# A change to a kernel

A Trainium2 kernel in Tile for eight cores. Each change is traced through the code before it is run; then its result is given, and at the end why.

## The inputs

From the reference program:

~~~python
kernel_name = 'mk_vit_tower_cls_d2_tok_img768_r4_572872'
~~~

The reference program's inputs, by name, type and shape, before any split over the cores:

~~~text
x: bfloat16 [32, 3, 112, 112]
cls_tok: bfloat16 [1, 1, 192]
L0_tok_W: bfloat16 [192, 768]
L0_attn_V_w: bfloat16 [16, 192]
L0_attn_U_w: bfloat16 [192, 16]
L0_attn_E1_w: bfloat16 [64, 192]
L0_attn_E1_b: bfloat16 [64]
L0_attn_E2_w: bfloat16 [3, 64]
L0_attn_E2_b: bfloat16 [3]
L0_attn_a_base: bfloat16 [192]
L0_attn_a_delta: bfloat16 [192]
L0_attn_C_w: bfloat16 [192, 192]
L0_attn_G_w: bfloat16 [192, 192]
L0_attn_G_b: bfloat16 [192]
L0_ffn_Wg: bfloat16 [192, 8]
L0_ffn_W1: bfloat16 [8, 192, 768]
L0_ffn_b1: bfloat16 [8, 768]
L0_ffn_W2: bfloat16 [8, 768, 192]
L0_ffn_b2: bfloat16 [8, 192]
L1_attn_Wqr: bfloat16 [192, 192]
L1_attn_Wqi: bfloat16 [192, 192]
L1_attn_Wkr: bfloat16 [192, 192]
L1_attn_Wki: bfloat16 [192, 192]
L1_attn_Wv: bfloat16 [192, 192]
L1_ffn_enc_w: bfloat16 [192, 64]
L1_ffn_enc_b: bfloat16 [64]
L1_ffn_sw_w: bfloat16 [64, 8]
L1_ffn_sw_b: bfloat16 [8]
L1_ffn_w1: bfloat16 [8, 192, 64]
L1_ffn_b1: bfloat16 [8, 64]
L1_ffn_w2: bfloat16 [8, 64, 192]
L1_ffn_b2: bfloat16 [8, 192]
~~~

## The kernel

This version passes the check below.

~~~python
import concourse.bass as bass
from concourse import mybir
AF = mybir.ActivationFunctionType
OP = mybir.AluOpType
AX = mybir.AxisListType
F32 = mybir.dt.float32
BF = mybir.dt.bfloat16
EPS = 1e-5
BIG = 1e30
def input_shard_spec():
    return {"x": (("core_a", "core_b", "hbm"), None, None, None)}
def kernel(tc, ins, outs):
    nc = tc.nc
    out = outs[0]
    V, A, G, T = nc.vector, nc.scalar, nc.gpsimd, nc.tensor
    with (
        tc.sbuf_pool(name="const", bufs=1) as cp,
        tc.sbuf_pool(name="work", bufs=2) as wp,
        tc.tile_pool(name="psa", bufs=2, space=bass.MemoryType.PSUM) as psa,
        tc.tile_pool(name="pst", bufs=2, space=bass.MemoryType.PSUM) as pst,
        tc.tile_pool(name="psb", bufs=4, space=bass.MemoryType.PSUM) as psb,
        tc.manual_schedule(),
    ):
        def ct(shape, dt, name):
            return cp.tile(shape, dt, name=name)
        A.preload_act_table_set("gelu_and_others")
        x = ins["x"]
        dma = nc.sync.dma_start
        xr0 = [ct([84, 8, 7, 16], BF, f"xr0{i}") for i in range(2)]
        for i in range(2):
            dma(
                out=xr0[i][:].rearrange("p y n w -> p (y n w)"),
                in_=x[:, :, :, :].rearrange("b c (n h y) w -> h (b c n) (y w)", h=2, y=8)[i],
            )
        wt = ct([96, 2, 768], BF, "wt")
        dma(out=wt[:], in_=ins["L0_tok_W"][:, :].rearrange("(k p) h -> p k h", p=96))
        zz = ct([128, 256], BF, "zz")
        V.memset(zz[:], 0.0)
        ident = ct([128, 128], BF, "ident")
        G.memset(ident[:], 0.0)
        G.affine_select(out=ident[:], in_=ident[:], pattern=[[-1, 128]], compare_op=OP.not_equal, fill=1.0, base=0, channel_multiplier=1)
        xT0 = ct([128, 2, 3, 4, 64], BF, "xT0")
        V.memset(xT0[:, :, :, :, 0:1].rearrange("p h c b o -> p (h c b) o"), 0.0)
        V.memset(xT0[:, :, :, :, 50:64].rearrange("p h c b o -> p (h c b) o"), 0.0)
        rv = ct([4, 96], BF, "rv")
        e1T = ct([97, 2, 128], BF, "e1T")
        V.memset(e1T[:, :, 64:128], 0.0)
        cls = ct([1, 192], BF, "cls")
        dma(out=cls[:], in_=ins["cls_tok"][0])
        e1 = ct([64, 192], BF, "e1")
        dma(out=e1[:], in_=ins["L0_attn_E1_w"][:, :])
        uu_ = ct([96, 2, 16], BF, "uu_")
        dma(out=uu_[:], in_=ins["L0_attn_U_w"][:, :].rearrange("(k p) r -> p k r", p=96))
        vw = ct([16, 192], BF, "vw")
        dma(out=vw[:], in_=ins["L0_attn_V_w"][:, :])
        dma(out=rv[0:2, :], in_=ins["L0_attn_a_base"][:].rearrange("(k p) -> k p", p=96))
        dma(out=rv[2:4, :], in_=ins["L0_attn_a_delta"][:].rearrange("(k p) -> k p", p=96))
        dma(out=e1T[96:97, 0, 0:64], in_=ins["L0_attn_E1_b"][:].rearrange("(o p) -> o p", o=1))
        e2 = ct([3, 65], BF, "e2")
        gwT = ct([97, 2, 192], BF, "gwT")
        G.dma_start(out=e2[:, 0:64], in_=ins["L0_attn_E2_w"][:, :])
        G.dma_start(out=e2[:, 64:65], in_=ins["L0_attn_E2_b"][:].rearrange("(p o) -> p o", o=1))
        G.dma_start(out=gwT[96:97, 0, :], in_=ins["L0_attn_G_b"][:].rearrange("(o p) -> o p", o=1))
        def load_sq(name):
            t = ct([96, 2, 192], BF, "n_" + name)
            dma(out=t[:], in_=ins[name][:, :].rearrange("(k p) h -> p k h", p=96))
            return t
        gw = load_sq("L0_attn_G_w")
        cw = load_sq("L0_attn_C_w")
        wg = ct([96, 2, 8], BF, "wg")
        dma(out=wg[:], in_=ins["L0_ffn_Wg"][:, :].rearrange("(k p) e -> p k e", p=96))
        wqr = load_sq("L1_attn_Wqr")
        wqi = load_sq("L1_attn_Wqi")
        wkr = load_sq("L1_attn_Wkr")
        wki = load_sq("L1_attn_Wki")
        wv = load_sq("L1_attn_Wv")
        b2m = ct([128, 192], BF, "b2m")
        G.memset(b2m[:], 0.0)
        w1 = ct([97, 8, 2, 768], BF, "w1")
        w2 = ct([128, 8, 6, 192], BF, "w2")
        dma(out=w1[96:97, :, 0, :], in_=ins["L0_ffn_b1"][:, :].rearrange("(o e) h -> o e h", o=1))
        for e in range(0, 8, 2):
            for ee in (e, e + 1):
                dma(out=w1[0:96, ee], in_=ins["L0_ffn_W1"][ee].rearrange("(k p) h -> p k h", p=96))
                if ee == 0:
                    dma(out=b2m[0:8, :], in_=ins["L0_ffn_b2"][:, :])
            dma(
                out=w2[:, e : e + 2].rearrange("p e j c -> p e (j c)"),
                in_=ins["L0_ffn_W2"][e : e + 2].rearrange("e (p j) c -> p e (j c)", j=6),
            )
        enc = ct([97, 2, 128], BF, "enc")
        sww = ct([128, 8], BF, "sww")
        encT = ct([128, 2, 98], BF, "encT")
        def load_router():
            G.memset(enc[:], 0.0)
            G.memset(sww[:], 0.0)
            G.memset(encT[64:128], 0.0)
            G.memset(encT[64:65, 0, 96:97], 1.0)
            dma = G.dma_start
            dma(out=enc[0:96, :, 0:64], in_=ins["L1_ffn_enc_w"][:, :].rearrange("(k p) r -> p k r", p=96))
            dma(out=enc[96:97, 0, 0:64], in_=ins["L1_ffn_enc_b"][:].rearrange("(o p) -> o p", o=1))
            dma(out=sww[0:64, :], in_=ins["L1_ffn_sw_w"][:, :])
            dma(out=sww[64:65, :], in_=ins["L1_ffn_sw_b"][:].rearrange("(o p) -> o p", o=1))
        w1s = ct([97, 2, 512], BF, "w1s")
        for k in range(2):
            dma(
                out=w1s[0:96, k].rearrange("p (e r) -> p e r", e=8),
                in_=ins["L1_ffn_w1"][:, 96 * k : 96 * k + 96, :].rearrange("e p r -> p e r"),
            )
        def load_b1s():
            G.dma_start(out=w1s[96:97, 0, :], in_=ins["L1_ffn_b1"][:, :].rearrange("(o e) r -> o (e r)", o=1))
        w2s = ct([128, 4, 192], BF, "w2s")
        dma(
            out=w2s[:].rearrange("p j c -> p (j c)"),
            in_=ins["L1_ffn_w2"][:, :, :].rearrange("e r c -> (e r) c").rearrange("(p j) c -> p (j c)", j=4),
        )
        b2s = ct([128, 192], BF, "b2s")
        G.memset(b2s[:], 0.0)
        dma(out=b2s[0:8, :], in_=ins["L1_ffn_b2"][:, :])
        cls1h = ct([1, 128], BF, "cls1h")
        V.memset(cls1h[:], 0.0)
        V.memset(cls1h[:, 0:128:64], 1.0)
        mhalf = ct([128, 2], F32, "mhalf")
        V.memset(mhalf[:, 0:1], -0.5)
        V.memset(mhalf[:, 1:2], 0.5)
        sts = [ct([128, 9], F32, f"st{i}") for i in range(4)]
        for st_ in sts:
            V.memset(st_[:, 6:8], 0.0)
            V.memset(st_[:, 8:9], 192 * EPS)
        st_n = [0]
        lams, hEs, hTs, Ps, vaugs = [], [], [], [], []
        xTs = {}
        for g in range(2):
            xTs["x1T", g] = ct([97, 2, 128], BF, f"x1T{g}")
            V.memset(xTs["x1T", g][96:97, 0, :], 1.0)
            lam = ct([96, 2, 2, 64], F32, f"lam{g}")
            V.memset(lam[:], 0.0)
            lams.append(lam)
            hE = ct([65, 100], BF, f"hE{g}")
            V.memset(hE[64:65, :], 1.0)
            hEs.append(hE)
        sel3 = ct([3, 192], BF, "sel3")
        G.memset(sel3[:], 1.0)
        G.affine_select(out=sel3[:], in_=sel3[:], pattern=[[1, 192]], compare_op=OP.is_ge, fill=0.0, base=0, channel_multiplier=-64)
        G.affine_select(out=sel3[:], in_=sel3[:], pattern=[[-1, 192]], compare_op=OP.is_ge, fill=0.0, base=63, channel_multiplier=64)
        load_router()
        for i in range(8):
            hT = ct([128, 3, 2, 64], BF, f"hT{i}")
            hTs.append(hT)
        selE = ct([128, 128], BF, "selE")
        qs = [ct([128, 3, 2, 64], BF, f"q{g}") for g in range(2)]
        gTs = [ct([128, 4, 2, 64], BF, f"g4{g}") for g in range(2)]
        gbs = [ct([128, 128], BF, f"gb{g}") for g in range(2)]
        nss = [ct([128, 128], BF, f"ns{g}") for g in range(2)]
        def ones_rows(names):
            for nm in names:
                for g in range(2):
                    xTs[nm, g] = ct([97, 2, 128], BF, f"{nm}{g}")
                    G.memset(xTs[nm, g][96:97, 0, :], 1.0)
        x4c = [ct([128, 97], BF, f"x4c{k}") for k in range(2)]
        x2Ts = [[ct([97 - k, 128], BF, f"x2T{g}{k}") for k in range(2)] for g in range(2)]
        def mid_consts():
            for g in range(2):
                G.memset(gbs[g][:], 0.0)
            for hT in hTs:
                G.memset(hT[:, :, :, 50:64], 0.0)
        def late_consts():
            for g in range(2):
                G.memset(nss[g][:], 0.0)
                G.memset(qs[g][:, :, :, 50:64].rearrange("p j b t -> p (j b) t"), 0.0)
                G.memset(gTs[g][:, :, :, 50:64].rearrange("p j b t -> p (j b) t"), 0.0)
            ones_rows(("x4T",))
            G.memset(x4c[1][:, 96:97], 0.0)
            load_b1s()
            G.memset(selE[:], -BIG)
            G.affine_select(out=selE[:], in_=selE[:], pattern=[[1, 128]], compare_op=OP.is_ge, fill=0.0, base=0, channel_multiplier=-16)
            G.affine_select(out=selE[:], in_=selE[:], pattern=[[-1, 128]], compare_op=OP.is_ge, fill=0.0, base=15, channel_multiplier=16)
            for g in range(2):
                P = ct([128, 6, 2, 64], BF, f"P{g}")
                G.memset(P[:, :, :, 50:64].rearrange("p i s t -> p (i s) t"), 0.0)
                Ps.append(P)
                va = ct([128, 2, 6, 2, 17], BF, f"va{g}")
                G.memset(va[:], 0.0)
                G.memset(va[0:64, :, :, 0, 16:17], 1.0)
                G.memset(va[64:128, :, :, 1, 16:17], 1.0)
                vaugs.append(va)
        def warm(ap, n):
            for _ in range(n):
                T.matmul(ap, zz[:, 0:128], zz[:, 0 : ap.shape[-1]], start=True, stop=True)
        def ps_t(shape, dt=BF):
            return pst.tile(shape, dt, tag="t", name="pt")
        def ps_a(shape):
            return psa.tile(shape, F32, tag="a", name="pa")
        def ps_b():
            return psb.tile([128, 512], F32, tag="b", name="pb")
        wu = ps_b()
        warm(wu[:, 0:256], 12)
        xr1 = [ct([84, 7, 8, 16], BF, f"xr1{i}") for i in range(2)]
        for i in range(2):
            for eng, n0, n1 in ((V.tensor_copy, 0, 5), (A.copy, 5, 7)):
                eng(out=xr1[i][:, n0:n1], in_=xr0[i][:, :, n0:n1].rearrange("p y n w -> p n y w"))
        wtT = ct([128, 2, 3, 192], BF, "wtT")
        wps = [psb.tile([128, 1024], BF, tag="b", name="wps") for _ in range(2)]
        for half in range(2):
            pt = ps_t([128, 7, 84])
            for n in range(7):
                T.transpose(pt[:, n], xr1[half][:, n].rearrange("p y w -> p (y w)"), ident[0:84, 0:84])
            for c in range(3):
                (A.copy if half == 0 else V.tensor_copy)(
                    out=xT0[:, half, c, :, 1:50].rearrange("p b (n m) -> p m b n", m=7),
                    in_=pt[:].rearrange("p m (b c n) -> p c m b n", b=4, c=3)[:, c],
                )
        for half in range(2):
            for c in range(3):
                for k in range(2):
                    o = 384 * half + c
                    T.transpose(wps[half][:, 192 * c + 96 * k : 192 * c + 96 * k + 96], wt[:, k, o : o + 382 : 3], ident[0:96, 0:96])
            (A.copy if half == 0 else V.tensor_copy)(
                out=wtT[:, half], in_=wps[half][:, 0:576].rearrange("p (c d) -> p c d", c=3)
            )
        def embed(g):
            ph = ps_a([128, 192])
            T.matmul(ph[:], cls1h[:], cls[:], start=True, stop=False)
            for half in range(2):
                for c in range(3):
                    lhsT = xT0[:, half, c, 2 * g : 2 * g + 2].rearrange("p b s -> p (b s)")
                    T.matmul(ph[:], lhsT, wtT[:, half, c], start=False, stop=(half == 1 and c == 2))
            return ph
        def ln_moments(src):
            st = sts[st_n[0] % 4]
            st_n[0] += 1
            V.bn_stats(out=st[:, 0:6], in_=src)
            return st
        def ln_rstd(st, act=False):
            mv = wp.tile([128, 2], F32, tag="mv", name="mv", bufs=4)
            V.bn_aggr(out=mv[:], in_=st[:])
            rs = wp.tile([128, 1], F32, tag="rs", name="rs", bufs=4)
            if act:
                A.activation(rs[:], mv[:, 1:2], AF.Ln)
                A.activation(rs[:], rs[:], AF.Exp, scale=-0.5)
                return mv, rs
            G.tensor_tensor(out=rs[:], in0=mv[:, 1:2], in1=mhalf[:, 0:1], op=OP.pow)
            return mv, rs
        def ln_stats(src, act=False):
            return ln_rstd(ln_moments(src), act)
        def ln_apply(src, st, eng=None):
            mv, rs = st
            xn = wp.tile([128, 192], BF, tag="xn", name="xn", bufs=4)
            (eng or V).tensor_scalar(xn[:], src, mv[:, 0:1], rs[:], op0=OP.subtract, op1=OP.mult)
            return xn
        def used(xT):
            return xT.rearrange("p (b t) -> p b t", b=2)[:, :, 0:50]
        def to_feat(xn, g, name, eng):
            if (name, g) not in xTs:
                xTs[name, g] = ct([97, 2, 128], BF, f"{name}{g}")
            xT = xTs[name, g]
            p = ps_t([96, 2, 128])
            for k in range(2):
                T.transpose(p[:, k], xn[:, 96 * k : 96 * k + 96], ident[:])
            eng(out=xT[0:96], in_=p[:])
            return xT
        def settle(g, ph):
            h = ct([128, 192], F32, f"h1{g}")
            A.copy(out=h[:], in_=ph[:])
            return h
        ph0 = embed(0)
        st0 = ln_stats(ph0[:])
        ph0 = settle(0, ph0)
        rvT = ct([96, 4], F32, "rvT")
        pt = ps_t([96, 6])
        T.transpose(pt[:, 0:4], rv[:], ident[0:4, 0:4])
        A.copy(out=rvT[:], in_=pt[:, 0:4])
        pt = ps_t([96, 2, 64])
        for k in range(2):
            T.transpose(pt[:, k], e1[:, 96 * k : 96 * k + 96], ident[0:64, 0:64])
        A.copy(out=e1T[0:96, :, 0:64], in_=pt[:])
        ph1 = embed(1)
        uT = ct([16, 192], BF, "uT")
        pt = ps_t([16, 192])
        for k in range(2):
            T.transpose(pt[:, 96 * k : 96 * k + 96], uu_[:, k], ident[0:96, 0:96])
        A.copy(out=uT[:], in_=pt[:])
        td = ct([96, 2], F32, "td")
        A.activation(td[:], rvT[:, 2:4], AF.Tanh)
        pe2 = ps_t([65, 192], F32)
        T.matmul(pe2[:], e2[:], sel3[:], start=True, stop=True)
        e2T = ct([65, 192], BF, "e2T")
        A.copy(out=e2T[:], in_=pe2[:])
        pe2 = ps_b()
        warm(pe2[:, 0:256], 1)
        vuT = ct([96, 2, 192], BF, "vuT")
        for k in range(2):
            T.matmul(pe2[0:96, 192 * k : 192 * k + 192], vw[:, 96 * k : 96 * k + 96], uT[:], start=True, stop=True)
        A.copy(out=vuT[:], in_=pe2[0:96, 0:384].rearrange("p (k c) -> p k c", k=2))
        def transpose_sq(src, pool=None):
            if pool is None:
                p = ps_t([96, 2, 192])
            elif pool == 2:
                p = psa.tile([96, 2, 192], BF, tag="a", name="pw")
            else:
                p = psb.tile([96, 2, 192], BF, tag="b", name="pw")
            for k in range(2):
                for m in range(2):
                    T.transpose(p[:, k, 96 * m : 96 * m + 96], src[:, m, 96 * k : 96 * k + 96], ident[0:96, 0:96])
            return p
        cwT = ct([96, 2, 192], BF, "cwT")
        sc_l = ct([96, 2], F32, "sc_l")
        bi_l = ct([96, 2], F32, "bi_l")
        wqa = ct([96, 2, 12, 2, 16], BF, "wqa")
        wka = ct([96, 2, 12, 2, 16], BF, "wka")
        wkb = ct([96, 2, 12, 2, 16], BF, "wkb")
        wva = ct([96, 2, 2, 96], BF, "wva")
        wfold = ct([97, 2, 8], BF, "wfold")
        def prep_k(src, ra, rb, sign, pool, eng):
            p = transpose_sq(src, pool)
            ps_ = p[:].rearrange("p k (h d) -> p (k h) d", d=16)
            yield
            V.tensor_copy(out=wka[:].rearrange("p k h r d -> p (k h) r d")[:, :, ra], in_=ps_)
            yield
            eng(wkb[:].rearrange("p k h r d -> p (k h) r d")[:, :, rb], ps_, sign)
            yield
        def prep_qkv(i):
            def view(p):
                return p[:].rearrange("p k (h d) -> p (k h) d", d=16)
            def dst(t, ri):
                return t[:].rearrange("p k h r d -> p (k h) r d")[:, :, ri, :]
            if i == 0:
                A.copy(out=dst(wqa, 0), in_=view(transpose_sq(wqr, 2)))
            elif i == 4:
                p = transpose_sq(wqi)
                return lambda: A.copy(out=dst(wqa, 1), in_=view(p))
            else:
                p = transpose_sq(wv)
                for k in range(2):
                    for s_ in range(2):
                        A.copy(
                            out=wva[:, k, s_].rearrange("p (a j d) -> p a j d", a=2, j=3),
                            in_=p[:, k].rearrange("p (j a s d) -> p s a j d", j=3, a=2, s=2)[:, s_],
                        )
        def prep_router():
            p = ps_t([128, 2, 98])
            T.transpose(p[:, 0, 0:97], enc[0:97, 0], ident[0:97, 0:97])
            T.transpose(p[:, 1, 0:96], enc[0:96, 1], ident[0:96, 0:96])
            A.copy(out=encT[0:64, 0, 0:97], in_=p[0:64, 0, 0:97])
            A.copy(out=encT[0:64, 1, 0:96], in_=p[0:64, 1, 0:96])
            yield
            pm = ps_t([97, 2, 8], F32)
            T.matmul(pm[:, 0], encT[:, 0, 0:97], sww[:], start=True, stop=True)
            T.matmul(pm[0:96, 1], encT[:, 1, 0:96], sww[:], start=True, stop=True)
            A.copy(out=wfold[0:97, 0], in_=pm[0:97, 0])
            A.copy(out=wfold[0:96, 1], in_=pm[0:96, 1])
            yield
        set6_after = []
        last_exp = {}
        def l0(g, ph, st):
            st = st or ln_stats(ph[:])
            xn = ln_apply(ph[:], st)
            yield
            xT = xTs["x1T", g]
            p = ps_t([96, 2, 128])
            for k in range(2):
                T.transpose(p[:, k], xn[:, 96 * k : 96 * k + 96], ident[:])
            yield
            r1 = ct([128, 192], F32, f"r1{g}")
            V.tensor_tensor(out=r1[:], in0=ph[:], in1=xn[:], op=OP.add)
            V.tensor_copy(out=xT[0:96], in_=p[:])
            yield
            pe = ps_t([128, 128], F32)
            warm(pe[:], 3 if g == 0 else 0)
            for k in range(2):
                T.matmul(pe[:, 0:100], e1T[0 : 97 - k, k], used(xT[0 : 97 - k, k]), start=(k == 0), stop=(k == 1))
            hE = hEs[g]
            A.activation(hE[0:64, :], pe[0:64, 0:100], AF.Gelu)
            pbu = ps_b()
            pz = ps_b()
            for m in range(2):
                for k in range(2):
                    T.matmul(pbu[0:96, 128 * m : 128 * m + 128], vuT[:, k, 96 * m : 96 * m + 96], xT[0:96, k], start=(k == 0), stop=(k == 1))
            yield
            warm(pz[:, 0:256], 2 if g == 0 else 0)
            for m in range(2):
                T.matmul(pz[0:96, 100 * m : 100 * m + 100], e2T[:, 96 * m : 96 * m + 96], hE[:], start=True, stop=True)
            tz = wp.tile([96, 2, 100], F32, tag="tz", name="tz")
            for m in range(2):
                A.activation(tz[:, m], pz[0:96, 100 * m : 100 * m + 100], AF.Tanh, scale=0.5)
            tl = wp.tile([96, 2, 100], F32, tag="tl", name="tl")
            for m in range(2):
                A.activation(tl[:, m], tz[:, m], AF.Tanh, bias=bi_l[:, m : m + 1], scale=sc_l[:, m : m + 1])
            yield
            pg = ps_a([128, 256])
            T.matmul(pg[:, 0:192], xT[0:97, 0], gwT[0:97, 0], start=True, stop=False)
            T.matmul(pg[:, 0:192], xT[0:96, 1], gwT[0:96, 1], start=False, stop=True)
            tg = wp.tile([128, 192], F32, tag="tg", name="tg")
            A.activation(tg[:], pg[:, 0:192], AF.Tanh, scale=0.5)
            yield
            lam = lams[g]
            S = wp.tile([96, 2, 128], BF, tag="S", name="S")
            for m in range(2):
                V.tensor_scalar(
                    lam[:, m, :, 1:50], tl[:, m].rearrange("p (b t) -> p b t", b=2)[:, :, 1:50],
                    0.5, 0.5, op0=OP.mult, op1=OP.add,
                )
            yield
            for m in range(2):
                V.tensor_tensor_scan(
                    out=S[:, m], data0=lam[:, m].rearrange("p b t -> p (b t)"),
                    data1=pbu[0:96, 128 * m : 128 * m + 128], initial=0.0, op0=OP.mult, op1=OP.add,
                )
                yield
            py = ps_a([128, 256])
            for k in range(2):
                T.matmul(py[:, 0:192], S[:, k], cwT[:, k], start=(k == 0), stop=(k == 1))
            gy = wp.tile([128, 192], F32, tag="gy", name="gy")
            A.activation(gy[:], py[:, 0:192], AF.Gelu)
            yield
            t1 = wp.tile([128, 192], F32, tag="t1", name="t1")
            V.scalar_tensor_tensor(t1[:], tg[:], 1.0, gy[:], op0=OP.add, op1=OP.mult)
            h2 = ct([128, 192], F32, f"h2{g}")
            V.scalar_tensor_tensor(h2[:], t1[:], 0.5, r1[:], op0=OP.mult, op1=OP.add)
            st2 = ln_moments(h2[:])
            mv = wp.tile([128, 2], F32, tag="mv", name="mv", bufs=4)
            V.bn_aggr(out=mv[:], in_=st2[:])
            xc = [wp.tile([128, 97 - k], BF, tag=f"xc{k}", name="xc") for k in range(2)]
            G.tensor_tensor(out=xc[0][:, 96:97], in0=mv[:, 1:2], in1=mhalf[:, 1:2], op=OP.pow)
            rs = ct([128, 1], F32, f"rs2{g}")
            G.tensor_tensor(out=rs[:], in0=mv[:, 1:2], in1=mhalf[:, 0:1], op=OP.pow)
            for k in (1, 0):
                V.tensor_scalar(xc[k][:, 0:96], h2[:, 96 * k : 96 * k + 96], mv[:, 0:1], None, op0=OP.subtract)
            yield (h2, (xc, rs))
        def gates(g, h2, xn, res):
            xc, rs = xn
            xT = x2Ts[g]
            for k in (1, 0):
                p = ps_t([97 - k, 128])
                T.transpose(p[:], xc[k][:], ident[:])
                (V.tensor_copy if g == 0 and k == 0 else A.copy)(out=xT[k][:], in_=p[:])
            res["xT"] = xT
            yield
            pl = ps_t([128, 8], F32)
            for k in range(2):
                T.matmul(pl[:], xT[k][0:96], wg[:, k], start=(k == 0), stop=(k == 1))
            yield
            mx = wp.tile([128, 8], F32, tag="mx", name="mx")
            V.max(out=mx[:], in_=pl[:])
            d = wp.tile([128, 8], F32, tag="d8", name="d8")
            V.tensor_scalar(d[:], pl[:], mx[:, 0:1], rs[:], op0=OP.subtract, op1=OP.mult)
            lg = wp.tile([128, 8], F32, tag="lg", name="lg")
            V.tensor_copy(out=lg[:], in_=pl[:])
            th = wp.tile([128, 8], F32, tag="th", name="th")
            A.activation(th[:], d[:], AF.Tanh, scale=0.5)
            yield
            den = wp.tile([128, 8], F32, tag="den", name="den")
            V.tensor_scalar(den[:], th[:], -1.0, 1.0, op0=OP.mult, op1=OP.add)
            V.reciprocal(den[:], den[:])
            p = wp.tile([128, 8], F32, tag="p8", name="p8")
            s8 = wp.tile([128, 1], F32, tag="s8", name="s8")
            V.scalar_tensor_tensor(p[:], th[:], 1.0, den[:], op0=OP.add, op1=OP.mult, accum_out=s8[:])
            r = wp.tile([128, 1], F32, tag="r8", name="r8")
            V.reciprocal(r[:], s8[:])
            gm = wp.tile([128, 8], F32, tag="gm", name="gm")
            V.scalar_tensor_tensor(gm[:], lg[:], mx[:, 1:2], p[:], op0=OP.is_ge, op1=OP.mult)
            gt = ct([128, 8], F32, f"gt{g}")
            V.tensor_scalar(gt[:], gm[:], r[:], rs[:], op0=OP.mult, op1=OP.mult)
            res["gt"] = gt
            gb = gbs[g]
            G.tensor_scalar(gb[:, 0:8], gm[:], r[:], None, op0=OP.mult)
            yield
            p = ps_t([128, 128])
            T.transpose(p[:], gb[:], ident[:])
            gT = wp.tile([128, 128], BF, tag="gT", name="gT")
            V.tensor_copy(out=gT[:], in_=p[:])
            yield
            pb2 = ps_t([128, 192], F32)
            T.matmul(pb2[:], gT[:], b2m[:], start=True, stop=True)
            acc = res["acc"] if res.get("begun") else res["h2"]
            V.tensor_tensor(out=acc[:], in0=pb2[:], in1=acc[:], op=OP.add)
            yield
        cnt = [0]
        def ex_l1(g, e, xT, pbs=None):
            pbs = pbs or [ps_b(), ps_b()]
            hs = []
            for n in range(2):
                for m in range(3):
                    for k in range(2):
                        kk = 97 if k == 0 else 96
                        T.matmul(
                            pbs[n][:, 100 * m : 100 * m + 100], w1[0:kk, e, k, 3 * n + m :: 6],
                            used(xT[k][0:kk]),
                            start=(k == 0), stop=(k == 1),
                        )
                hT = hTs[cnt[0] % 8]
                cnt[0] += 1
                src = pbs[n][:, 0:300].rearrange("p (m t) -> p m t", t=50)
                dst = hT[:].rearrange("p m b t -> p (m b) t")[:, :, 0:50]
                if (g, e) == (1, 6):
                    on_act = n == 1
                else:
                    on_act = (g, e) != (1, 3) and (n == 0 or (g == 1 and e in (0, 1, 2, 4, 6, 7)) or (g == 0 and e in (0, 1, 2, 3, 5, 6)))
                if on_act:
                    A.activation(dst, src, AF.Relu)
                else:
                    V.tensor_scalar(dst, src, 0.0, None, op0=OP.max)
                hs.append(hT)
            return hs
        def ex_l2(g, e, hs, res, first):
            po = ps_a([128, 192])
            for m in range(6):
                T.matmul(po[:], hs[m // 3][:, m % 3].rearrange("p b t -> p (b t)"), w2[:, e, m], start=(m == 0), stop=(m == 5))
            return po
        def ex_acc(g, e, po, res):
            base = res["h2"] if e == 0 else res["acc"]
            res["begun"] = True
            V.scalar_tensor_tensor(res["acc"][:], po[:], res["gt"][:, e : e + 1], base[:], op0=OP.mult, op1=OP.add)
        def attn(g, acc, res):
            st = ln_stats(acc[:], g == 1)
            yield
            xn = ln_apply(acc[:], st)
            yield
            xT = to_feat(xn, g, "x3T", A.copy if g == 0 else V.tensor_copy)
            yield
            def proj(w, p=None):
                p = ps_a([128, 3, 100]) if p is None else p
                for j in range(3):
                    for k in range(2):
                        T.matmul(
                            p[:, j], w[:, k, 4 * j : 4 * j + 4].rearrange("p h r d -> p (h r d)"),
                            used(xT[0:96, k]), start=(k == 0), stop=(k == 1),
                        )
                return p
            kk = wp.tile([128, 3, 2, 2, 64], BF, tag="kk", name="kk")
            kv = kk[:].rearrange("p j b r t -> p (j b) r t")
            V.tensor_copy(out=kv[:, :, 0, 0:50], in_=proj(wka)[:].rearrange("p j (b t) -> p (j b) t", b=2))
            yield
            q = qs[g]
            A.copy(out=q[:].rearrange("p j b t -> p (j b) t")[:, :, 0:50], in_=proj(wqa)[:].rearrange("p j (b t) -> p (j b) t", b=2))
            yield
            pk = [ps_b()[:, 0:300].rearrange("p (j t) -> p j t", j=3) for _ in range(g + 1)]
            for j in range(3):
                for k in range(2):
                    T.matmul(
                        pk[j // 2 * g][:, j], wkb[:, k, 4 * j : 4 * j + 4].rearrange("p h r d -> p (h r d)"),
                        used(xT[0:96, k]), start=(k == 0), stop=(k == 1),
                    )
            if g == 0:
                A.copy(out=kv[:, :, 1, 0:50], in_=pk[0].rearrange("p j (b t) -> p (j b) t", b=2))
            else:
                V.tensor_copy(out=kv[:, 0:4, 1, 0:50], in_=pk[0][:, 0:2].rearrange("p j (b t) -> p (j b) t", b=2))
                A.copy(out=kv[:, 4:6, 1, 0:50], in_=pk[1][:, 2].rearrange("p (b t) -> p b t", b=2))
            yield
            va = vaugs[g]
            P = Ps[g]
            sqs = []
            def values():
                pv = ps_a([128, 2, 96])
                for b in range(2):
                    for s_ in range(2):
                        for k in range(2):
                            T.matmul(
                                pv[64 * s_ : 64 * s_ + 64, b], xT[0:96, k, 64 * b : 64 * b + 64],
                                wva[:, k, s_], start=(k == 0), stop=(k == 1),
                            )
                return pv
            def evac_v(pv):
                for s_ in range(2):
                    (V.tensor_copy if g == 0 else A.copy)(
                        out=va[64 * s_ : 64 * s_ + 64, :, :, s_, 0:16],
                        in_=pv[64 * s_ : 64 * s_ + 64].rearrange("p b (i d) -> p b i d", d=16),
                    )
            if g == 1:
                pv = values()
                yield
            for hp in range(2):
                ps = [ps_b(), ps_b()]
                for j in range(3):
                    for b in range(2):
                        for h2_ in range(2):
                            hh = hp * 2 + h2_
                            T.matmul(
                                ps[h2_][64 * b : 64 * b + 64, 100 * j : 100 * j + 100],
                                q[32 * hh : 32 * hh + 32, j, b],
                                kk[32 * hh : 32 * hh + 32, j, b, :, 0:50],
                                start=True, stop=True,
                            )
                if g == 1:
                    for h2_ in range(2):
                        sq = wp.tile([128, 3, 2, 50], F32, tag=f"sqb{hp}{h2_}", name="sq", bufs=1)
                        A.activation(sq[:].rearrange("p j r t -> p (j r t)"), ps[h2_][:, 0:300], AF.Square, scale=0.25)
                        sqs.append(sq)
                    yield
                    continue
                sq = wp.tile([128, 6, 2, 50], F32, tag="sq", name="sq")
                for h2_ in range(2):
                    A.activation(
                        sq[:, 3 * h2_ : 3 * h2_ + 3].rearrange("p j r t -> p (j r t)"), ps[h2_][:, 0:300], AF.Square, scale=0.25
                    )
                sqs.append(sq)
                yield
            if g == 0:
                evac_v(values())
                yield
            ss = [None, None]
            def mag(hp):
                sq = sqs[hp]
                u = wp.tile([128, 6, 51], F32, tag="u", name="u")
                V.scalar_tensor_tensor(u[:, :, 0:50], sq[:, :, 0], 1e-18, sq[:, :, 1], op0=OP.max, op1=OP.add)
                ss[hp] = u
            def peak(hp):
                u = ss[hp]
                V.tensor_reduce(out=u[:, :, 50:51], in_=u[:, :, 0:50], axis=AX.X, op=OP.max)
            def root(hp):
                s = wp.tile([128, 6, 51], F32, tag="s", name="s")
                A.activation(s[:], ss[hp][:], AF.Ln)
                A.activation(s[:], s[:], AF.Exp, scale=0.5)
                ss[hp] = s
            def sub(hp):
                s = ss[hp]
                (G if g == 0 else V).tensor_tensor(out=s[:, :, 0:50], in0=s[:, :, 0:50], in1=s[:, :, 50:51].to_broadcast([128, 6, 50]), op=OP.subtract)
            def expo(hp):
                A.activation(
                    P[:, 3 * hp : 3 * hp + 3].rearrange("p j s t -> p s j t")[:, :, :, 0:50],
                    ss[hp][:].rearrange("p (s j) t -> p s j t", s=2)[:, :, :, 0:50], AF.Exp,
                )
            PT = wp.tile([128, 6, 128], BF, tag="PT", name="PT")
            def turn(hp):
                pT = ps_t([128, 3, 128])
                for i in range(3):
                    T.transpose(pT[:, i], P[:, 3 * hp + i].rearrange("p s t -> p (s t)"), ident[:])
                V.tensor_copy(out=PT[:, 3 * hp : 3 * hp + 3], in_=pT[:])
            if g == 0:
                mag(0)
                mag(1)
                peak(0)
                yield
                root(0)
                yield
                peak(1)
                yield
                sub(0)
                yield
                root(1)
                yield
                expo(0)
                yield
                sub(1)
                yield
                expo(1)
                yield
                turn(0)
                yield
                turn(1)
                yield
            else:
                us = [wp.tile([128, 3, 51], F32, tag=f"ub{i}", name="u", bufs=1) for i in range(4)]
                sb = [wp.tile([128, 3, 51], F32, tag=f"sb{i}", name="s", bufs=1) for i in range(4)]
                def mag3(i):
                    V.scalar_tensor_tensor(us[i][:, :, 0:50], sqs[i][:, :, 0], 1e-18, sqs[i][:, :, 1], op0=OP.max, op1=OP.add)
                def peak3(i):
                    V.tensor_reduce(out=us[i][:, :, 50:51], in_=us[i][:, :, 0:50], axis=AX.X, op=OP.max)
                def log3(i):
                    A.activation(sb[i][:], us[i][:], AF.Ln)
                def root3(i):
                    A.activation(sb[i][:], sb[i][:], AF.Exp, scale=0.5)
                for f, i in (
                    (mag3, 0), (mag3, 1), (peak3, 0), (mag3, 2), (peak3, 1), (mag3, 3), (peak3, 2), (peak3, 3),
                    (log3, 0), (root3, 0), (log3, 1), (root3, 1), (log3, 2), (log3, 3), (root3, 2), (root3, 3),
                ):
                    f(i)
                yield
                for i in range(4):
                    V.tensor_tensor(
                        out=sb[i][:, :, 0:50], in0=sb[i][:, :, 0:50], in1=sb[i][:, :, 50:51].to_broadcast([128, 3, 50]), op=OP.subtract
                    )
                    A.activation(P[:, 3 * (i // 2) : 3 * (i // 2) + 3, i % 2, 0:50], sb[i][:, :, 0:50], AF.Exp)
                evac_v(pv)
                yield
                turn(0)
                yield
                turn(1)
                yield
            pc = ps_a([128, 12, 17])
            for i in range(6):
                for b in range(2):
                    T.matmul(
                        pc[64 * b : 64 * b + 64, 2 * i : 2 * i + 2].rearrange("p s d -> p (s d)"),
                        PT[:, i, 64 * b : 64 * b + 64],
                        va[:, b, i].rearrange("p s d -> p (s d)"), start=True, stop=True,
                    )
            yield
            rc = wp.tile([128, 12], F32, tag="rc", name="rc")
            V.reciprocal(rc[:], pc[:, :, 16])
            cx = wp.tile([128, 12, 16], F32, tag="cx", name="cx")
            V.tensor_tensor(out=cx[:], in0=pc[:, :, 0:16], in1=rc[:].unsqueeze(2).to_broadcast([128, 12, 16]), op=OP.mult)
            h3 = ct([128, 192], F32, f"h3{g}")
            (G if g == 0 else V).tensor_tensor(
                out=h3[:].rearrange("p (j a e) -> p a j e", j=3, a=2),
                in0=cx[:].rearrange("p (a j s) d -> p a j (s d)", a=2, j=3),
                in1=acc[:].rearrange("p (j a e) -> p a j e", j=3, a=2), op=OP.add,
            )
            res["h3"] = h3
            yield
        osb = ct([128, 2, 192], BF, "osb")
        every = [[ct([25, 8, 2, 192], BF, f"every{g}{b}") for b in range(2)] for g in range(2)]
        def ffn(g, res):
            h3 = res["h3"]
            xT = xTs["x4T", g]
            st = ln_moments(h3[:])
            yield
            mv = wp.tile([128, 2], F32, tag="mv", name="mv", bufs=4)
            V.bn_aggr(out=mv[:], in_=st[:])
            rs = wp.tile([128, 1], F32, tag="rs", name="rs", bufs=4)
            if g == 0:
                A.activation(rs[:], mv[:, 1:2], AF.Ln)
                A.activation(rs[:], rs[:], AF.Exp, scale=-0.5)
                yield
                xn = ln_apply(h3[:], (mv, rs))
                yield
                to_feat(xn, g, "x4T", A.copy)
                xr = xT
                yield
            else:
                lnv = wp.tile([128, 1], F32, tag="lnv", name="lnv")
                A.activation(lnv[:], mv[:, 1:2], AF.Ln)
                yield
                xc = x4c
                V.tensor_scalar(xc[0][:, 0:96], h3[:, 0:96], mv[:, 0:1], None, op0=OP.subtract)
                A.activation(xc[0][:, 96:97], lnv[:], AF.Exp, scale=0.5)
                A.activation(rs[:], lnv[:], AF.Exp, scale=-0.5)
                V.tensor_scalar(xc[1][:, 0:96], h3[:, 96:192], mv[:, 0:1], None, op0=OP.subtract)
                yield
                dg = ct([128, 128], BF, "dg")
                V.tensor_scalar(dg[:], ident[:], rs[:], None, op0=OP.mult)
                yield
                xr = ct([97, 2, 128], BF, "x4r")
                p = ps_t([97, 2, 128])
                for k in (1, 0):
                    T.transpose(p[:, k], xc[k][:], ident[:])
                V.tensor_copy(out=xr[:], in_=p[:])
                yield
                px = ps_a([128, 2, 128])
                for k in range(2):
                    T.matmul(px[0:96, k], xc[k][:, 0:96], dg[:], start=True, stop=True)
            lg = ps_t([128, 8], F32)
            T.matmul(lg[:], xr[0:97, 0], wfold[0:97, 0], start=True, stop=False)
            T.matmul(lg[:], xr[0:96, 1], wfold[0:96, 1], start=False, stop=True)
            yield
            nb_ = 1 if g == 0 else 2
            phs = [ps_b()[:, 0:400].rearrange("p (m t) -> p m t", m=4) for _ in range(nb_)]
            ph = [phs[m * nb_ // 4][:, m % (4 // nb_)] for m in range(4)]
            def hidden():
                for m in range(4):
                    T.matmul(ph[m], w1s[0:97, 0, m::4], used(xT[0:97, 0]), start=(m % (4 // nb_) == 0), stop=False)
                    T.matmul(ph[m], w1s[0:96, 1, m::4], used(xT[0:96, 1]), start=False, stop=False)
            if g == 0:
                hidden()
                yield
            else:
                V.tensor_copy(out=xT[0:96, 0], in_=px[0:96, 0])
            mx = wp.tile([128, 8], F32, tag="mx", name="mx")
            V.max(out=mx[:], in_=lg[:])
            if g == 0:
                yield
            else:
                V.tensor_copy(out=xT[0:96, 1], in_=px[0:96, 1])
            ns = nss[g]
            V.tensor_scalar(ns[:, 0:8], lg[:], mx[:, 0:1], None, op0=OP.is_lt)
            yield
            d = wp.tile([128, 8], F32, tag="d8", name="d8")
            p8 = wp.tile([128, 8], F32, tag="p8", name="p8")
            s8 = wp.tile([128, 1], F32, tag="s8", name="s8")
            r = wp.tile([128, 1], F32, tag="r8", name="r8")
            if g == 0:
                V.tensor_scalar(d[:], lg[:], mx[:, 0:1], None, op0=OP.subtract)
                A.activation(p8[:], d[:], AF.Exp, accum_out=s8[:])
            else:
                V.tensor_scalar(d[:], lg[:], mx[:, 0:1], rs[:], op0=OP.subtract, op1=OP.mult)
                A.activation(p8[:], d[:], AF.Tanh, scale=0.5)
            yield
            p = ps_t([128, 128])
            T.transpose(p[:], ns[:], ident[:])
            if g == 1:
                hidden()
            nsT = wp.tile([128, 128], BF, tag="nsT", name="nsT")
            V.tensor_copy(out=nsT[:], in_=p[:])
            yield
            ohT = wp.tile([128, 128], BF, tag="ohT", name="ohT")
            V.tensor_scalar(ohT[:], p[:], -1.0, 1.0, op0=OP.mult, op1=OP.add)
            if g == 0:
                V.reciprocal(r[:], s8[:])
            yield
            for m in range(4):
                T.matmul(ph[m], selE[:], used(nsT[:]), start=False, stop=(m % (4 // nb_) == 4 // nb_ - 1))
            po = ps_a([128, 192])[:]
            T.matmul(po, ohT[:], b2s[:], start=True, stop=False)
            yield
            gT = gTs[g]
            w_ = 4 // nb_
            for i in range(nb_):
                A.activation(
                    gT[:, i * w_ : i * w_ + w_].rearrange("p m b t -> p (m b) t")[:, :, 0:50],
                    phs[i][:, 0:w_].rearrange("p m (b t) -> p (m b) t", b=2), AF.Gelu,
                )
            yield
            if g == 1:
                den = wp.tile([128, 8], F32, tag="den", name="den")
                V.tensor_scalar(den[:], p8[:], -1.0, 1.0, op0=OP.mult, op1=OP.add)
                V.reciprocal(den[:], den[:])
                V.scalar_tensor_tensor(p8[:], p8[:], 1.0, den[:], op0=OP.add, op1=OP.mult, accum_out=s8[:])
                V.reciprocal(r[:], s8[:])
            yield
            for m in range(4):
                T.matmul(po, gT[:, m].rearrange("p b t -> p (b t)"), w2s[:, m], start=False, stop=(m == 3))
            V.scalar_tensor_tensor(osb[:, g], po, r[:], h3[:], op0=OP.mult, op1=OP.add)
            yield
        def go(gen, n=1):
            v = None
            for _ in range(n):
                v = next(gen)
            return v
        R = [{}, {}]
        for g in range(2):
            R[g]["acc"] = ct([128, 192], F32, f"acc{g}")
        spin = [None]
        def dummy(n, keep=False):
            w_ = spin[0] or ps_b()
            if keep:
                spin[0] = w_
            warm(w_[:, 0:256], n)
        L = [l0(0, ph0, st0), l0(1, ph1, None)]
        go(L[0], 2)
        A.copy(out=cwT[:], in_=transpose_sq(cw, 1)[:])
        go(L[0])
        V.tensor_scalar(sc_l[:], td[:], 0.25, None, op0=OP.mult)
        V.scalar_tensor_tensor(bi_l[:], rvT[:, 0:2], 0.5, sc_l[:], op0=OP.mult, op1=OP.add)
        gps = transpose_sq(gw, 1)
        go(L[0])
        A.copy(out=gwT[0:96], in_=gps[:])
        go(L[1])
        go(L[0])
        KR = prep_k(wkr, 0, 1, 1.0, 1, lambda o, i, m: A.copy(out=o, in_=i))
        KI = prep_k(wki, 1, 0, -1.0, 2, lambda o, i, m: V.tensor_scalar(o, i, m, None, op0=OP.mult))
        go(KR)
        d_ = ps_b()
        warm(d_[:, 0:256], 3)
        go(L[0])
        go(L[1])
        go(L[0], 3)
        go(L[1])
        RT = prep_router()
        go(RT)
        warm(d_[:, 0:256], 3)
        go(L[0])
        go(RT)
        go(KR)
        go(L[1])
        go(KR)
        go(KI)
        mid_consts()
        h2A, xn2A = go(L[0])
        go(L[1], 2)
        pb0 = [ps_b(), ps_b()]
        go(L[1])
        warm(pb0[0][:, 0:256], 8)
        R[0]["h2"] = h2A
        GA = gates(0, h2A, xn2A, R[0])
        go(GA)
        prep_qkv(0)
        evac_qi = prep_qkv(4)
        go(L[1])
        go(GA)
        hts = [None] * 17
        hts[0] = ex_l1(0, 0, R[0]["xT"], pb0)
        go(GA)
        go(L[1])
        go(KI, 2)
        evac_qi()
        go(GA)
        hts[1] = ex_l1(0, 1, R[0]["xT"])
        late_consts()
        units = [(g, e) for g in range(2) for e in range(8)]
        steps = {}
        def at(u, slot, f):
            steps.setdefault((u, slot), []).append(f)
        def later(gen, n=1):
            return lambda: go(gen, n)
        GB = [None]
        def end_b():
            R[1]["h2"] = hx[0][0]
            GB[0] = gates(1, *hx[0], R[1])
        hx = [None]
        def nb():
            hx[0] = go(L[1])
        gb_ = lambda: go(GB[0])
        at(2, 1, nb)
        at(2, 1, later(GA))
        at(3, 1, nb)
        at(4, 1, end_b)
        at(4, 1, later(GA))
        at(4, 0, lambda: prep_qkv(3))
        at(6, 0, gb_)
        at(6, 1, gb_)
        at(7, 0, gb_)
        at(8, 0, lambda: start_attn(0))
        at(8, 0, gb_)
        at(9, 0, lambda: A.preload_act_table_set("natural_log_exp_and_others"))
        at(10, 0, gb_)
        at(11, 1, gb_)
        AT = [None, None]
        FF = [None, None]
        def start_attn(g):
            AT[g] = attn(g, R[g]["acc"], R[g])
            go(AT[g])
        nxt = lambda: go(AT[0])
        for u_, sl in (
            (9, 0), (10, 1), (11, 0), (11, 1), (12, 0),
            (12, 1), (13, 1), (13, 1),
            (14, 0), (14, 1),
        ):
            at(u_, sl, nxt)
        for u in range(16):
            g, e = units[u]
            if u + 1 < 16 and u >= 1:
                hts[u + 1] = ex_l1(*units[u + 1], R[units[u + 1][0]]["xT"])
            for f in steps.get((u, 0), []):
                f()
            po = ex_l2(g, e, hts[u], R[g], False)
            ex_acc(g, e, po, R[g])
            for f in steps.get((u, 1), []):
                f()
        start_attn(1)
        go(AT[0])
        dummy(16)
        go(AT[1])
        go(AT[0], 4)
        go(AT[1], 2)
        go(AT[0])
        go(AT[1])
        go(AT[1], 2)
        go(AT[0])
        go(AT[1])
        go(AT[0])
        go(AT[1])
        dummy(2)
        go(AT[0])
        dummy(18, True)
        go(AT[1])
        go(AT[0])
        FF[0] = ffn(0, R[0])
        go(AT[1])
        go(FF[0])
        go(AT[1])
        go(FF[0])
        dummy(1)
        go(AT[1])
        dummy(3)
        go(AT[1])
        go(FF[0], 2)
        dummy(4)
        go(AT[1])
        FF[1] = ffn(1, R[1])
        go(FF[0], 2)
        dummy(4)
        go(FF[1])
        go(FF[0])
        go(FF[1])
        go(FF[0])
        go(FF[1])
        go(FF[0])
        A.preload_act_table_set("gelu_and_others")
        go(FF[1])
        go(FF[0])
        dummy(2)
        go(FF[1])
        go(FF[0])
        go(FF[1])
        go(FF[0])
        with tc.collective(
            replica_groups=[list(range(8))], shared_outs=[every[g][b][:] for g in range(2) for b in range(2)], sems=4
        ) as cc:
            ov = out[:, :, :].rearrange("(r c b) (t w) f -> c b t r (w f)", r=8, c=2, w=2)
            def cast(g):
                for b in range(2):
                    cc.remote_dma_broadcast_einops(
                        every[g][b][:], osb[64 * b : 64 * b + 50, g], remote_sem=cc.sems[2 * g + b],
                        repeat="R (p w) f -> S p R w f", sizes={"w": 2},
                    )
            def store(g):
                for b in range(2):
                    cc.wait_inc(cc.sems[2 * g + b], 16, acquire=[every[g][b][:]])
                    dma(out=ov[g, b], in_=every[g][b][:].rearrange("p r w f -> p r (w f)"))
            go(FF[1])
            go(FF[0], 2)
            go(FF[1], 6)
            go(FF[0])
            cast(0)
            go(FF[1])
            cast(1)
            store(0)
            store(1)
~~~

## The check

Each version is built for the chip and then run in the instruction-level simulator with its race detector on. The run must end, and the outputs must be finite and agree with the reference within bounds. A version can fail by a data race, a semaphore race, a deadlock, NaN or inf, wrong values, a read of memory that it has not written, or a refusal by the build. The simulator fills memory that was never written with NaN and refuses most reads of bytes that still belong to an earlier tile. Tile gives a tile its slot at its first write; tiles of one tag take their slots in the order in which the code first writes them, while other ready work may be reordered; a deadlock over slots is found when the kernel is built.

## Change 1, to the kernel above

~~~diff
--- before.py
+++ after.py
@@ -602,7 +602,10 @@
             def mag(hp):
                 sq = sqs[hp]
                 u = wp.tile([128, 6, 51], F32, tag="u", name="u")
-                V.scalar_tensor_tensor(u[:, :, 0:50], sq[:, :, 0], 1e-18, sq[:, :, 1], op0=OP.max, op1=OP.add)
+                if hp == 0:
+                    V.scalar_tensor_tensor(u[:, :, 0:50], sq[:, :, 0], 1e-18, sq[:, :, 1], op0=OP.max, op1=OP.add)
+                else:
+                    G.scalar_tensor_tensor(u[:, :, 0:50], sq[:, :, 0], 1e-18, sq[:, :, 1], op0=OP.max, op1=OP.add)
                 ss[hp] = u
             def peak(hp):
                 u = ss[hp]
@@ -661,8 +664,8 @@
                 def root3(i):
                     A.activation(sb[i][:], sb[i][:], AF.Exp, scale=0.5)
                 for f, i in (
-                    (mag3, 0), (mag3, 1), (peak3, 0), (mag3, 2), (peak3, 1), (mag3, 3), (peak3, 2), (peak3, 3),
-                    (log3, 0), (root3, 0), (log3, 1), (root3, 1), (log3, 2), (log3, 3), (root3, 2), (root3, 3),
+                    (mag3, 0), (mag3, 1), (peak3, 0), (peak3, 1), (mag3, 2), (mag3, 3), (peak3, 2), (peak3, 3),
+                    (log3, 0), (log3, 1), (root3, 0), (root3, 1), (log3, 2), (log3, 3), (root3, 2), (root3, 3),
                 ):
                     f(i)
                 yield
@@ -670,10 +673,15 @@
                     V.tensor_tensor(
                         out=sb[i][:, :, 0:50], in0=sb[i][:, :, 0:50], in1=sb[i][:, :, 50:51].to_broadcast([128, 3, 50]), op=OP.subtract
                     )
+                def prob(i):
                     A.activation(P[:, 3 * (i // 2) : 3 * (i // 2) + 3, i % 2, 0:50], sb[i][:, :, 0:50], AF.Exp)
+                prob(0)
+                prob(1)
+                yield
+                turn(0)
+                prob(2)
+                prob(3)
                 evac_v(pv)
-                yield
-                turn(0)
                 yield
                 turn(1)
                 yield
@@ -931,7 +939,9 @@
         dummy(16)
         go(AT[1])
         go(AT[0], 4)
-        go(AT[1], 2)
+        go(AT[1])
+        dummy(2)
+        go(AT[1])
         go(AT[0])
         go(AT[1])
         go(AT[1], 2)
~~~

### Trace

1. Hunks in order.
- Hunk 1, `mag(hp)`: for `hp == 1` the op moves from `V` to `G`. It touches `sq` (tag "sq", F32 [128,6,2,50]) and `u` (tag "u", F32 [128,6,51]). Only batch group 0 calls `mag`.
- Hunk 2, the 16-entry list: `peak3(1)` moves ahead of `mag3(2)`, and `log3(1)` ahead of `root3(0)`. It touches `us[0..3]` and `sb[0..3]`, each with its own tag and `bufs=1`.
- Hunk 3: the Exp writes of `P` leave the subtraction loop and become `prob(i)`. `prob(0)` and `prob(1)` come before the first yield. `turn(0)`, `prob(2)`, `prob(3)` and `evac_v(pv)` come after it. It touches `P`, `sb`, `pv` (PSUM tag "a", 2 slots), `va`, `PT` and `pT` (tag "t", 2 slots).
- Hunk 4: `go(AT[1], 2)` becomes one step, `dummy(2)`, one step. It touches one PSUM tile of tag "b" (4 slots).

2. Hunk 1, operands. The instruction is `G.scalar_tensor_tensor(u[:, :, 0:50], sq[:, :, 0], 1e-18, sq[:, :, 1], op0=OP.max, op1=OP.add)`. Does any operand sit in PSUM, where GpSimd has no port? Both `sq` and `u` come from `wp`, declared by `tc.sbuf_pool(name="work", bufs=2)`, so the PSUM rule is not met. All three tensors start at partition 0, are F32 and have shape [128,6,50]. The scalar is an immediate. Each Q7 core reads and writes only its own 16 partitions.

3. Does the engine offer this opcode? The code already runs `G.tensor_tensor` with `OP.subtract`, `OP.add` and `OP.pow`, and `G.tensor_scalar` with `OP.mult`, but no `G.scalar_tensor_tensor`. The Trainium skill does not say that GpSimd lacks the form, nor that it has it; its GPSIMD page treats elementwise work there as slow but possible. This stays open as a risk of refusal; no printed line shows a fault.

4. Hunk 1, ordering. `mag(1)` follows the two Square activations that fill `sq` for `hp == 1`. `peak(1)` on `V` reads `u[:, :, 0:50]` and writes `u[:, :, 50:51]`. `root(1)` on `A` reads all 51 columns. These are accesses to one Tile-tracked tile, so each cross-engine edge gets its semaphore. The 51st column has a writer before `root`: `peak(1)` is step 12 of `AT[0]`, `root(1)` step 14.

Can `G` close a cycle? The steps place `mag(0)`, `mag(1)` and `peak(0)` at step 10 (unit 14, slot 0), `root(0)` at 11, `peak(1)` at 12 and `sub(0)` on `G` at 13. So `G` sees `mag(1)`, then `sub(0)`. `mag(1)` needs earlier work on `A`; `sub(0)` needs `root(0)`, which needs `peak(0)` and `mag(0)` on `V`. No edge goes backwards. "u" has two slots for the two tiles of this group; the second group uses tags "ub0" to "ub3".

5. Hunk 2. The new order is `mag3` 0,1; `peak3` 0,1; `mag3` 2,3; `peak3` 2,3; then log 0,1, root 0,1, log 2,3, root 2,3. All 16 entries remain, each exactly once. For i = 0, 1 and 3, magnitude precedes peak, peak precedes log, log precedes root. `sb[i]` is first written by `log3(i)` over its full width, and `root3(i)` works in place. With separate tags, no slot is shared. This closes on the list itself.

6. Hunk 3, coverage of `P`. Is every column written before its transpose? `prob(0)` writes `P[:, 0:3, 0, 0:50]`, `prob(1)` writes `P[:, 0:3, 1, 0:50]`, `prob(2)` writes `P[:, 3:6, 0, 0:50]` and `prob(3)` writes `P[:, 3:6, 1, 0:50]`. `turn(0)` reads `P[:, 0..2]`, which calls 0 and 1 fill earlier. `turn(1)` reads `P[:, 3..5]` one step after calls 2 and 3. Columns 50:64 come from the `G.memset(P[:, :, :, 50:64]...)` in `late_consts`. All four subtractions still run in the loop before `prob(0)`, so each `sb[i]` holds its shifted value. `prob` sits outside the loop and takes its own `i`; no stale loop variable is read.

7. Hunk 3, yields. Before: one after the evacuation, one after `turn(0)`, one after `turn(1)`. After: one after `prob(1)`, one after `evac_v(pv)`, one after `turn(1)`. Three in both, so later `go` calls meet the same stages.

8. Hunk 3, the later release of `pv`. Does a third "a" tile start while `pv` and another are held? Stages of `AT[1]`: 7 is `values()`, 8 and 9 are scores, 10 is the list, 11 is subtract plus `prob(0)`/`prob(1)`, 12 is `turn(0)` plus evacuation, 13 is `turn(1)`, 14 is `pc`. The main schedule from stage 7 on: `AT[0]` 18, `AT[1]` 8, `AT[0]` 19, `AT[1]` 9, `dummy(2)`, `AT[0]` 20 (its `pc`, second "a" slot), `dummy(18, True)`, `AT[1]` 10, `AT[0]` 21 (reads that `pc` for the last time), `AT[1]` 11, `FF[0]` 1, `AT[1]` 12.

Between the old and new evacuation run `FF[0]` stage 1, which is `ln_moments(h3[:])` on `V`, with no PSUM tile, and `turn(0)`, `prob(2)` and `prob(3)`, with no "a" tile. The next "a" tile is `pc` of `AT[1]` stage 14. By then both earlier tiles have been read. Peak use is two of two slots, so no slot wait runs backwards.

9. Engine queues around the move. `A` now has `prob(0)`, `prob(1)`, `prob(2)`, `prob(3)`, then two copies of `evac_v`. `V` has four subtractions, the `bn_stats`, then the `pT` copy. `T` has the transposes of `turn(0)`, which wait for the first two Exp calls. Neither the last two Exp calls nor the copies need `turn(0)`, so there is no ring. `bn_stats` waits for `h3` of group 0, made on `G` from `cx`, issued in `AT[0]` 21 before these. `va` is read by the stage-14 matmuls, after `evac_v` in the code; the tracked write-read edge covers it. Its ones columns and zeros come from `late_consts`.

10. Bank safety of the moved reads. `pv` and `pT` are separate PSUM tiles, and live tiles never share a bank. The `A` copy of `pv` and the PE transposes into `pT` therefore cannot collide.

11. Hunk 4. `spin[0]` is still `None` there, since `dummy(18, True)` comes later, so `dummy(2)` takes a fresh `ps_b()`. Its two matmuls write `w_[:, 0:256]` from `zz`, zeroed by `V.memset(zz[:], 0.0)`. Nobody reads the tile; it is released after its last matmul. At this point the score tiles of `AT[0]` have their Square readers issued at stages 7 and 8, and the `pk` tiles of `AT[1]` come only at stage 6. Four slots, none held by unissued work.

Does the one extra allocation hurt the held `spin` tile later? After `spin`, the "b" allocations are one for `FF[0]` and two for `FF[1]`: with `spin` four in total, matching four slots even if slots rotate. The split keeps two `AT[1]` advances, stages 3 and 4.

12. Weighing. Slots, coverage, yields and queue order all close. The riskiest new access is the GpSimd write of `u` that `V` then reads, closed by the tracked tile `u` and its SBUF pool. The remaining doubt is whether the build accepts `scalar_tensor_tensor` on that engine; nothing printed refuses it. The forecast is a pass, with a build refusal as the main alternative.

Verdict before the run: it passes the check (chance of passing: 73 in 100).

### Result

The version was refused by the build.

~~~text
ValueError: I-1138: Engine Pool is invalid for TensorScalarPtr instruction. Must be DVE. A scalar_tensor_tensor runs only on the Vector engine (DVE), and the compiler refuses the program. Use nc.vector.scalar_tensor_tensor
~~~

## Trying a fix

The message says that a scalar_tensor_tensor is lowered to a TensorScalarPtr instruction that must run on DVE, and that engine Pool is invalid for it. The line that brings this about is `G.scalar_tensor_tensor(u[:, :, 0:50], sq[:, :, 0], 1e-18, sq[:, :, 1], op0=OP.max, op1=OP.add)`, the `else` branch that hunk 1 added to `mag`. The call `mag(1)` of group 0 reaches it while the kernel is built. Step 3 left this open without settling it. Every other `scalar_tensor_tensor` is issued on `V`. A repair has to keep the second magnitude on Pool with forms that Pool takes. The kernel already issues `G.tensor_scalar` for `gb` and `G.tensor_tensor` for `rs`, so the fused operation splits into a maximum with 1e-18, then an addition in place in `u`. Sending it back to `V` would undo the move.

~~~diff
--- before.py
+++ after.py
@@ -606,5 +606,6 @@
                     V.scalar_tensor_tensor(u[:, :, 0:50], sq[:, :, 0], 1e-18, sq[:, :, 1], op0=OP.max, op1=OP.add)
                 else:
-                    G.scalar_tensor_tensor(u[:, :, 0:50], sq[:, :, 0], 1e-18, sq[:, :, 1], op0=OP.max, op1=OP.add)
+                    G.tensor_scalar(u[:, :, 0:50], sq[:, :, 0], 1e-18, None, op0=OP.max)
+                    G.tensor_tensor(out=u[:, :, 0:50], in0=u[:, :, 0:50], in1=sq[:, :, 1], op=OP.add)
                 ss[hp] = u
             def peak(hp):
~~~

Both replacement forms already run on `G`, and every operand is F32 in SBUF from partition 0. The maximum is exact and the addition rounds once, so the values stay the same. `u` is tracked, which orders the addition after the maximum and `peak(1)` after both. No tile or slot is added. The remaining risks are `OP.max` with an immediate on Pool, which no printed line uses there, and a fault in hunks 2 to 4 that the refusal hid; both look small. Chance of passing: 88 in 100.

The patched version passed the check.

The run confirms that the build accepts both Pool instructions and that the whole patched version, hunks 2 to 4 included, passes; it was not run on a chip. The patch cures the fault for the check and keeps the second magnitude on Pool. It gives up only the fused form: one instruction becomes two, the second in place in `u`. No run tested a hunk alone.

## Why change 1 failed

The rule that decides the case comes from the message: `scalar_tensor_tensor` is a Vector engine instruction, whatever its operands and their memory. Before the change, `mag` issued it on `V` for both values of `hp`, so the rule was kept. No order of events matters, since the refusal falls on the instruction itself.

On a chip. The build refuses this version, so no program exists and nothing reaches a chip.

The trace in hindsight. Step 3 reached the right place and did not settle it. It noted that the code has `G.tensor_tensor` and `G.tensor_scalar` "but no `G.scalar_tensor_tensor`", then closed with "no printed line shows a fault". Step 12 turned that open question into a forecast of a pass, with a build refusal as the main alternative.

The printed code pointed the other way, without proving it: each existing `scalar_tensor_tensor` is on `V`, while the arithmetic given to `G` uses only `tensor_tensor` and `tensor_scalar`.

Step 5 has a small gap: it names i = 0, 1 and 3 and omits 2, for which the order also holds. The patched version passed with hunks 2 to 4 in place, so the check found no second fault behind the refusal. That agrees with steps 6, 7 and 8, whose recounts of coverage, yields and slots hold.

To carry over. When a change moves an instruction from the Vector engine to Pool, check that this exact instruction form is allowed there, besides its operands' memory. Pool's accepting `tensor_tensor` and `tensor_scalar` does not show that it accepts `scalar_tensor_tensor`.
